# A change to a kernel

A Trainium2 kernel in Tile for eight cores. Each change is traced through the code before it is run; then its result is given, and at the end why.

## The inputs

From the reference program:

~~~python
kernel_name = 'mk_adaln_d1_jaxref_r4_600426'
_drawn_inputs = setup_float32
def setup_float32(seed: int=0):
    np.random.seed(seed)
    _w = jnp.asarray
    def _L0_attn_setup():
        import jax, jax.numpy as jnp
        import numpy as np
        D_MODEL = 256
        N_HEADS = 16
        D_HEAD = 64
        B, S = (8, 256)
        EPS = 1.1920929e-07
        key = jax.random.key(0)
        k1, k2, k3 = jax.random.split(key, 3)
        x = jax.random.normal(k1, (B, S, D_MODEL), dtype=jnp.float32)
        W_qkv = jax.random.normal(k2, (3 * N_HEADS * D_HEAD, D_MODEL), dtype=jnp.float32) * 0.02
        b_qkv = jnp.zeros((3 * N_HEADS * D_HEAD,), dtype=jnp.float32)
        W_o = jax.random.normal(k3, (D_MODEL, N_HEADS * D_HEAD), dtype=jnp.float32) * 0.02
        b_o = jnp.zeros((D_MODEL,), dtype=jnp.float32)
        return {'x': x, 'W_qkv': W_qkv, 'b_qkv': b_qkv, 'W_o': W_o, 'b_o': b_o}
    _L0_attn_in = _L0_attn_setup()
    def _L0_ffn_setup():
        import jax, jax.numpy as jnp
        import numpy as np
        B, S, D, H, E = (8, 512, 256, 1024, 16)
        key = jax.random.key(0)
        ks = jax.random.split(key, 4)
        sd = 1.0 / np.sqrt(D).astype(np.float32)
        sh = 1.0 / np.sqrt(H).astype(np.float32)
        return {'x': jax.random.normal(ks[0], (B, S, D), jnp.float32), 'Wg': jax.random.normal(ks[1], (D, E), jnp.float32) * sd, 'bg': jnp.zeros((E,), jnp.float32), 'W1': jax.random.normal(ks[2], (E, D, H), jnp.float32) * sd, 'b1': jnp.zeros((E, H), jnp.float32), 'W2': jax.random.normal(ks[3], (E, H, D), jnp.float32) * sh, 'b2': jnp.zeros((E, D), jnp.float32)}
    _L0_ffn_in = _L0_ffn_setup()
    _L0_c = _w((lambda *s: np.random.randn(*s).astype(np.float32) * 0.05)(4, 256))
    _L0_wmod = _w((lambda *s: np.random.randn(*s).astype(np.float32) * 0.05)(256, 6 * 256) * 256 ** (-0.5))
    _d = {'L0_attn_x': _L0_attn_in['x'], 'L0_attn_W_qkv': _L0_attn_in['W_qkv'], 'L0_attn_b_qkv': _L0_attn_in['b_qkv'], 'L0_attn_W_o': _L0_attn_in['W_o'], 'L0_attn_b_o': _L0_attn_in['b_o'], 'L0_ffn_Wg': _L0_ffn_in['Wg'], 'L0_ffn_bg': _L0_ffn_in['bg'], 'L0_ffn_W1': _L0_ffn_in['W1'], 'L0_ffn_b1': _L0_ffn_in['b1'], 'L0_ffn_W2': _L0_ffn_in['W2'], 'L0_ffn_b2': _L0_ffn_in['b2'], 'L0_c': _L0_c, 'L0_wmod': _L0_wmod}
    _x0 = _d['L0_attn_x']
    _d['L0_attn_x'] = jax.random.normal(jax.random.fold_in(jax.random.key(0), 1), (4, 1024, 256), dtype=_x0.dtype)
    del _x0
    return _d
def setup_float32(seed=0):
    import zlib
    import numpy as np
    out = dict(_drawn_inputs(seed))
    spreads = {'L0_attn_b_qkv': (0.0, 0.333),
     'L0_attn_b_o': (0.0, 0.296),
     'L0_ffn_bg': (0.0, 0.501),
     'L0_ffn_b1': (0.0, 0.8),
     'L0_ffn_b2': (0.0, 0.8)}
    factors = {'L0_attn_W_qkv': 4.907}
    for name, (base, spread) in spreads.items():
        noise = np.random.default_rng([zlib.crc32(name.encode()), seed]).standard_normal(out[name].shape)
        drawn = base * np.exp(spread * noise) if base else spread * noise
        out[name] = jnp.asarray(drawn.astype(out[name].dtype))
    for name, factor in factors.items():
        out[name] = (out[name] * factor).astype(out[name].dtype)
    return out
def setup_inputs():
    return {k: jnp.asarray(v).astype(jnp.bfloat16) for k, v in setup_float32(0).items()}
~~~

## The kernel

This version passes the check below. Parts that the changes do not touch are left out, as marked.

~~~python
from contextlib import ExitStack
import ml_dtypes
import numpy as np
import concourse.bass as bass
from concourse import mybir
BF = mybir.dt.bfloat16
F32 = mybir.dt.float32
I32 = mybir.dt.int32
ALU = mybir.AluOpType
ACTF = mybir.ActivationFunctionType
AX = mybir.AxisListType
GROUPS = [list(range(8))]
BIG = -1.0e30
# ... lines 14 to 21 left out
        "L0_ffn_W2": (all8, None, None),
        "L0_ffn_b2": (all8, None),
    }
def const_bf16():
# ... lines 26 to 36 stand in the diff
    return c.astype(ml_dtypes.bfloat16)
CF_ID, CF_RE, CF_E, CF_R32, CF_R64, CF_BASE, CF_S, CF_R512, CF_N = 0, 128, 144, 208, 272, 336, 400, 402, 914
def const_f32():
    c = np.zeros((128, CF_N), np.float32)
    c[:, CF_ID : CF_ID + 128] = np.eye(128)
    c[:, CF_RE : CF_RE + 16] = 16 - np.arange(16)
    c[:, CF_E : CF_E + 64] = np.tile(np.arange(16) * 256.0, 4)
    c[:, CF_R32 : CF_R32 + 64] = np.tile(np.arange(32) != 0, 2)
    c[:, CF_R64 : CF_R64 + 64] = np.tile(np.arange(16) != 0, 4)
    tt = np.arange(32)
    c[:, CF_BASE : CF_BASE + 64] = np.tile(((tt % 8) * 4 + tt // 8) * 128.0, 2)
    p = np.arange(128)
    c[:, CF_S] = p
    c[:, CF_S + 1] = p + 128
    c[:, CF_R512 : CF_R512 + 512] = np.tile(np.arange(32) != 0, 16)
    return c
def kernel(tc, ins, outs):
    with ExitStack() as st:
        build(tc, ins, outs, st)
def build(tc, ins, outs, st):
    nc = tc.nc
    V, A, P, G, S = nc.vector, nc.scalar, nc.tensor, nc.gpsimd, nc.sync
# ... lines 59 to 61 left out
    Wg, bg = ins["L0_ffn_Wg"], ins["L0_ffn_bg"]
    W1, b1, W2, b2 = ins["L0_ffn_W1"], ins["L0_ffn_b1"], ins["L0_ffn_W2"], ins["L0_ffn_b2"]
    cin, wmod = ins["L0_c"], ins["L0_wmod"]
    cb_d = nc.inline_tensor(const_bf16())
    cf_d = nc.inline_tensor(const_f32())
    cst = st.enter_context(tc.sbuf_pool(name="cst", bufs=1))
    wk = st.enter_context(tc.sbuf_pool(name="wk", bufs=3))
    pep = st.enter_context(tc.sbuf_pool(name="pep", bufs=10))
    ps = st.enter_context(tc.psum_pool(name="ps", bufs=3))
# ... lines 71 to 79 stand in the diff
        return cst.tile(shape, dt, name=name, tag=slots.get(name, name))
    def PS(shape, dt, name):
        return ps.tile(shape, dt, name=name, tag="s")
    def PZ(shape, dt, name):
        return pz.tile(shape, dt, name=name, tag="z")
    c_sb = T([4, 256], BF, "c_sb")
    A.dma_start(out=c_sb[:], in_=cin[:, :])
    x_sb = T([128, 8, 256], BF, "x_sb")
    xv = x[0].rearrange("(t p) d -> p t d", p=128)
    for q in range(4):
        S.dma_start(out=x_sb[:, 2 * q : 2 * q + 2], in_=xv[:, 2 * q : 2 * q + 2])
    cb = T([128, 1024], BF, "cb")
    A.dma_start(out=cb[:], in_=cb_d[:, :])
    wm = T([128, 2, 1536], BF, "wm")
    wmv = wmod[:, :].rearrange("(k p) n -> p k n", p=128)
    A.dma_start(out=wm[:, :, 0:512], in_=wmv[:, :, 0:512])
    wq = T([128, 3, 4, 256], BF, "wq")
    wqv = Wqkv[:, :].rearrange("(b p j) d -> j p b d", p=128, j=3)
    for j in range(3):
        S.dma_start(out=wq[:, j], in_=wqv[j])
    brow = T([1, 1536], BF, "brow")
    A.dma_start(out=brow[:], in_=bqkv[:].unsqueeze(0))
    cf = T([128, CF_N], F32, "cf")
    S.dma_start(out=cf[:], in_=cf_d[:, :])
    S.dma_start(out=wm[:, :, 512:1536], in_=wmv[:, :, 512:1536])
    wo = T([128, 2, 1024], BF, "wo")
    S.dma_start(out=wo[:], in_=Wo[:, :].rearrange("(k p) f -> p k f", p=128))
    wgb = T([128, 2, 16], BF, "wgb")
    S.dma_start(out=wgb[:], in_=Wg[:, :].rearrange("(k p) e -> p k e", p=128))
    bgb = T([128, 16], BF, "bgb")
    S.dma_start(out=bgb[:], in_=bg[:].unsqueeze(0).to_broadcast([128, 16]))
    bob = T([128, 256], BF, "bob")
    S.dma_start(out=bob[:], in_=bo[:].unsqueeze(0).to_broadcast([128, 256]))
    b1r = T([16, 128], BF, "b1r")
    S.dma_start(out=b1r[:], in_=b1[:, :].rearrange("e (m p) -> (e m) p", p=128))
    b2b = T([128, 2, 256], BF, "b2b")
    S.dma_start(out=b2b[:], in_=b2[:, :].unsqueeze(0).to_broadcast([128, 2, 256]))
    w1 = T([128, 2, 2, 1024], BF, "w1")
    w2 = T([128, 2, 8, 256], BF, "w2")
    for e in range(2):
# ... lines 120 to 129 stand in the diff
    A.preload_act_table_set("natural_log_exp_and_others")
    pidv = V.partition_id()
    pc = PZ([128, 2, 4], BF, "pc")
    for k in range(2):
        P.transpose(pc[:, k], c_sb[:, k * 128 : k * 128 + 128], idb[0:4, 0:4])
    sg = T([128, 3, 8], F32, "sg")
    pcv = pc[:].rearrange("p k b -> p (k b)")
    A.activation(out=sg[:, 0], in_=pcv, func=ACTF.Exp, scale=-1.0)
    V.tensor_scalar_add(out=sg[:, 0], in0=sg[:, 0], scalar1=1.0)
    V.reciprocal(out=sg[:, 1], in_=sg[:, 0])
    V.tensor_mul(out=sg[:, 2], in0=sg[:, 1], in1=pcv)
    sT = T([128, 3, 2, 4], BF, "sT")
    sTv = sT[:].rearrange("p s k b -> p s (k b)")
    V.tensor_copy(out=sTv[:, 0], in_=sg[:, 2])
    V.tensor_sub(out=sg[:, 0], in0=sg[:, 2], in1=sTv[:, 0])
    V.tensor_copy(out=sTv[:, 1], in_=sg[:, 0])
    V.tensor_sub(out=sg[:, 1], in0=sg[:, 0], in1=sTv[:, 1])
    V.tensor_copy(out=sTv[:, 2], in_=sg[:, 1])
    modT = T([128, 12, 4], F32, "modT")
    def mod_part(c0, c1):
        pm = PZ([128, 8, 12], F32, "pm")
        for c in range(c0, c1):
            for k in range(2):
                P.matmul(
                    pm[:, c - c0], lhsT=wm[:, k, c * 128 : c * 128 + 128], rhs=sT[:, :, k],
                    start=(k == 0), stop=(k == 1),
                )
        V.tensor_reduce(
            out=modT[:, c0:c1], in_=pm[:, 0 : c1 - c0].rearrange("p c (s b) -> p c b s", s=3), axis=AX.X, op=ALU.add
        )
    mod_part(0, 4)
    mo = T([128, 4], F32, "mo")
    V.tensor_copy(out=mo[:].unsqueeze(2), in_=modT[:, 0:4, bass.ds(pidv // 2, 1)])
    V.tensor_scalar_add(out=mo[:, 2:4], in0=mo[:, 2:4], scalar1=1.0)
# ... lines 164 to 170 left out
    rr = T([128, 1024], F32, "rr")
    for hf in range(2):
# ... lines 173 to 176 left out
        A.activation(out=rs[:, t0 : t0 + 4], in_=mv[:, t0 : t0 + 4, 1], func=ACTF.Ln, bias=eps5[:, 0:1])
        A.activation(out=rs[:, t0 : t0 + 4], in_=rs[:, t0 : t0 + 4], func=ACTF.Exp, scale=-0.5)
# ... lines 179 to 184 left out
        py = PS([128, 2, 4, 128], BF, "py")
# ... lines 186 to 188 left out
        for k in range(2):
            src = py[:, k].rearrange("p t q -> p (t q)")
# ... lines 191 to 196 left out
            else:
                A.activation(
                    out=hT[:, k, cs], in_=src, func=ACTF.Identity, scale=mo[:, 2 + k : 3 + k], bias=mo[:, k : k + 1]
                )
                G.tensor_mul(out=sq[:, k, cs], in0=hT[:, k, cs], in1=hT[:, k, cs])
        pr = PZ([128, 512], F32, "pr")
        for k in range(2):
            P.matmul(pr[:], lhsT=oneb, rhs=sq[:, k, cs], start=(k == 0), stop=(k == 1))
        A.activation(out=rr[:, cs], in_=pr[:], func=ACTF.Ln, scale=1.0 / 256, bias=eps5[:, 1:2])
        A.activation(out=rr[:, cs], in_=rr[:, cs], func=ACTF.Exp, scale=-0.5)
        for k in range(2):
            eng = V if k == 0 else G
            eng.tensor_mul(out=hn[:, k, cs], in0=hT[:, k, cs], in1=rr[:, cs])
    wT = T([128, 3, 2, 512], BF, "wT")
    def w_transpose(j):
        pw = PS([128, 2, 512], BF, "pw")
        for k in range(2):
            for b in range(4):
                P.transpose(pw[:, k, b * 128 : b * 128 + 128], wq[:, j, b, k * 128 : k * 128 + 128], idb)
        A.copy(out=wT[:, j], in_=pw[:])
    for j in range(3):
        w_transpose(j)
    pb = PS([128, 520], F32, "pb")
    bv3 = brow[:].rearrange("o (f j) -> o j f", j=3)
    P.matmul(pb[:, 0:512], lhsT=oneb[0:1, :], rhs=bv3[:, 2], start=True, stop=True)
    for j in range(2):
        for b in range(4):
            P.matmul(
                pb[:, 512 + j * 4 + b : 513 + j * 4 + b], lhsT=bv3[:, j, b * 128 : b * 128 + 128],
                rhs=oneb[0:1, 0:1], start=True, stop=True,
            )
    bvb = T([128, 520], F32, "bvb")
# ... lines 229 to 248 stand in the diff
            P.matmul(
                pv[:], lhsT=hn[:, k, t * 128 : t * 128 + 128], rhs=wT[:, 2, k], start=(k == 0), stop=(k == 1),
            )
        V.tensor_tensor(out=vv[:, t], in0=pv[:], in1=bvb[:, 0:512], op=ALU.add)
    zT = [T([128, 1024], BF, f"zT{p}") for p in range(4)]
    zall = T([128, 4, 8, 128], BF, "zall")
    def exchange(dst, src, pattern, kind="rearrange"):
        with tc.collective(replica_groups=GROUPS, shared_outs=[dst], sems=1) as cc:
            inc = cc.remote_dma_broadcast_einops(dst, src, remote_sem=cc.sems[0], **{kind: pattern})
# ... lines 258 to 503 stand in the diff
    A.activation(out=ex[:], in_=lg[:], func=ACTF.Exp)
    V.tensor_reduce(out=gate[:], in_=ex[:], axis=AX.X, op=ALU.add)
    V.reciprocal(out=gate[:], in_=gate[:])
    calv = cal[:].rearrange("p r (a b e) -> p a e b r", a=2, b=4)
    c2 = T([128, 2, 2, 4, 8], F32, "c2")
    for a in range(2):
        V.tensor_copy(out=c2[:, a], in_=calv[:, a, bass.ds(pidv * 2, 2)])
# ... lines 511 to 514 left out
    V.tensor_tensor_scan(
        out=p0[:], data0=cf[:, CF_R32 : CF_R32 + 64], data1=c2f[:, 0], initial=0.0, op0=ALU.mult, op1=ALU.add
    )
    V.tensor_sub(out=p0[:], in0=p0[:], in1=c2f[:, 0])
    V.tensor_sub(out=dd[:], in0=c2f[:, 1], in1=p0[:])
    V.tensor_add(out=dd[:], in0=dd[:], in1=cf[:, CF_BASE : CF_BASE + 64])
    ddv = dd[:].rearrange("p (e t) -> p e t", e=2)
    V.tensor_copy(out=dl[:, :, 0:1], in_=ddv[:, :, 0:1])
    V.tensor_sub(out=dl[:, :, 1:32], in0=ddv[:, :, 1:32], in1=ddv[:, :, 0:31])
    cmp = T([128, 2, 2, 32], F32, "cmp")
    b4 = [128, 2, 2, 32]
    sid = cf[:, CF_S : CF_S + 2]
    for e in range(2):
        V.tensor_tensor(
            out=cmp[:, e], in0=p0[:].rearrange("p (e t) -> p e t", e=2)[:, e].unsqueeze(1).to_broadcast([128, 2, 32]),
            in1=sid.unsqueeze(2).to_broadcast([128, 2, 32]), op=ALU.is_le,
        )
        V.tensor_mul(out=cmp[:, e], in0=cmp[:, e], in1=dl[:, e].unsqueeze(1).to_broadcast([128, 2, 32]))
    ix = T([128, 2, 2], F32, "ix")
    V.tensor_reduce(out=ix[:], in_=cmp[:], axis=AX.X, op=ALU.add)
    V.tensor_add(out=ix[:], in0=ix[:], in1=sid.unsqueeze(1).to_broadcast([128, 2, 2]))
# ... lines 536 to 539 left out
    hg = T([128, 4, 256], BF, "hg")
    for j in range(4):
        G.indirect_dma_start(
            out=hg[:, j], out_offset=None, in_=htab[:, :],
            in_offset=bass.IndirectOffsetOnAxis(ap=ixi[:, j : j + 1], axis=0),
        )
# ... lines 546 to 586 stand in the diff
    f3 = lambda t: t[:].rearrange("p e b r -> p (e b r)")
    V.tensor_tensor_scan(
        out=f3(pin), data0=cf[:, CF_R512 : CF_R512 + 512], data1=f3(ct), initial=0.0, op0=ALU.mult, op1=ALU.add
# ... lines 590 to 599 stand in the diff
    eb = T([128, 4], F32, "eb")
    V.tensor_reduce(out=pos[:], in_=ps4[:], axis=AX.X, op=ALU.add)
    V.tensor_mul(out=k1[:], in0=cf[:, CF_E : CF_E + 64].rearrange("p (b e) -> p b e", b=4), in1=oh[:])
    V.tensor_reduce(out=eb[:], in_=k1[:], axis=AX.X, op=ALU.add)
    keep = T([128, 4], F32, "keep")
    V.tensor_scalar(out=keep[:], in0=pos[:], scalar1=256.0, scalar2=None, op0=ALU.is_lt)
    V.tensor_mul(out=gate[:], in0=gate[:], in1=keep[:])
    V.tensor_scalar_min(out=pos[:], in0=pos[:], scalar1=255.0)
    sli = T([128, 4], I32, "sli")
    V.tensor_add(out=sli[:], in0=pos[:], in1=eb[:])
    yg = T([128, 4, 256], BF, "yg")
    fo = T([128, 4, 256], BF, "fo")
    fin = [pep.tile([128, 8, 256], BF, name="fin", tag="pe") for b in range(4)]
    tf = T([128, 4, 256], F32, "tf")
    for b in range(4):
        G.indirect_dma_start(
            out=yg[:, b], out_offset=None, in_=ytab[:, :],
            in_offset=bass.IndirectOffsetOnAxis(ap=sli[:, b : b + 1], axis=0),
        )
    for b in range(4):
        V.scalar_tensor_tensor(
# ... lines 621 to 626 stand in the diff
~~~

## The check

Each version is built for the chip and then run in the instruction-level simulator with its race detector on. The run must end, and the outputs must be finite and agree with the reference within bounds. A version can fail by a data race, a semaphore race, a deadlock, NaN or inf, wrong values, a read of memory that it has not written, or a refusal by the build. The simulator fills memory that was never written with NaN and refuses most reads of bytes that still belong to an earlier tile. Tile gives a tile its slot at its first write; tiles of one tag take their slots in the order in which the code first writes them, while other ready work may be reordered; a deadlock over slots is found when the kernel is built.

## Change 1, to the kernel above

~~~diff
--- before.py
+++ after.py
@@ -26,11 +26,8 @@
     c = np.zeros((128, 1024), np.float32)
     k = np.arange(128)
     c[:, 0:128] = np.eye(128)
-    for p in range(128):
-        for half in range(2):
-            r = half * 64 + (p % 64)
-            c[p, 128 + half * 128 : 256 + half * 128] = k > r
-            c[p, 384 + half * 128 + r] = BIG
+    c[:, 128:256] = k[None, :] > k[:, None]
+    c[:, 256:384] = BIG * np.eye(128)
     c[:, 640:768] = 1.0
     c[:, 768:896] = k[:, None] < k[None, :]
     c[:, 896:1024] = k[None, :]
@@ -71,9 +68,9 @@
     pz = st.enter_context(tc.psum_pool(name="pz", bufs=2))
     slots = {
         "hT": "s1", "zall": "s1", "x_sb": "s2", "x1": "s2", "y": "s3", "y2": "s3", "sq": "s4", "xg": "s4",
-        "rr": "s5", "sbr": "s5", "h2f": "s5", "wm": "s6", "yT": "s6", "wq": "s7", "woT": "s7", "wT": "s8",
+        "rr": "s5", "sbr": "s5", "wm": "s6", "yT": "s6", "wq": "s7", "woT": "s7", "wT": "s8",
         "cal": "s8", "wo": "s9", "tf": "s9", "qT0": "q0", "qT1": "q1", "qT2": "q2", "qT3": "q3", "kT0": "k0",
-        "kT1": "k1", "kT2": "k2", "kT3": "k3", "h2": "q0", "hs": "q1", "hg": "q2", "hgT": "q3", "ysb": "k0",
+        "kT1": "k1", "kT2": "k2", "kT3": "k3", "hs": "q1", "hg": "q2", "hgT": "q3", "ysb": "k0",
         "yg": "k1", "fo": "k2", "ct": "k3", "vv": "vv", "h1": "vv", "zT0": "z0", "pin": "z0",
     }
     def T(shape, dt, name):
@@ -120,10 +117,11 @@
         S.dma_start(out=w1[:, e], in_=W1[e].rearrange("(k p) h -> p k h", p=128))
         S.dma_start(out=w2[:, e], in_=W2[e].rearrange("(m p) d -> p m d", p=128))
     idb = cb[:, 0:128]
-    mskA = cb[:, 128:384].rearrange("p (h k) -> p h k", h=2)
-    mskB = cb[:, 384:640].rearrange("p (h k) -> p h k", h=2)
+    mskA, mskB = cb[:, 128:256], cb[:, 256:384]
     oneb, trib, iorow = cb[:, 640:768], cb[:, 768:896], cb[:, 896:1024]
     idf = cf[:, CF_ID : CF_ID + 128]
+    onef = T([128, 128], F32, "onef")
+    V.memset(onef[:], 1.0)
     eps5 = T([128, 2], F32, "eps5")
     V.memset(eps5[:, 0:1], 1e-5)
     V.memset(eps5[:, 1:2], 1.1920929e-07)
@@ -229,20 +227,36 @@
     V.tensor_copy(out=bvb[:], in_=pb[:])
     qT = [T([128, 1024], BF, f"qT{p}") for p in range(4)]
     kT = [T([128, 1024], BF, f"kT{p}") for p in range(4)]
+    kz = [T([128, 2, 1024], BF, f"kz{p}") for p in range(2)]
+    for t in kz:
+        G.memset(t[64:128, 0], 0.0)
+        G.memset(t[0:64, 1], 0.0)
     vv = T([128, 8, 512], BF, "vv")
-    def proj_qk(p, j, h):
-        dst = (qT, kT)[j][p]
+    def proj_mm(p, j, h):
         pq = PZ([128, 512], F32, "pq")
         for k in range(2):
             P.matmul(
                 pq[:], lhsT=wT[:, j, k, p * 128 : p * 128 + 128], rhs=hn[:, k, h * 512 : h * 512 + 512],
                 start=(k == 0), stop=(k == 1),
             )
+        return pq
+    def proj_out(p, j, h, pq):
+        dst = (qT, kT)[j][p][:, h * 512 : h * 512 + 512]
         bcol = bvb[:, 512 + j * 4 + p : 513 + j * 4 + p]
         if j == 0:
-            A.activation(out=dst[:, h * 512 : h * 512 + 512], in_=pq[:], func=ACTF.Identity, bias=bcol)
+            A.activation(out=dst, in_=pq[:], func=ACTF.Identity, bias=bcol)
+        elif p == 0:
+            V.tensor_scalar_add(out=kz[0][0:64, 0, h * 512 : h * 512 + 512], in0=pq[0:64], scalar1=bcol[0:64])
+            A.activation(
+                out=kz[0][64:128, 1, h * 512 : h * 512 + 512], in_=pq[64:128], func=ACTF.Identity, bias=bcol[64:128]
+            )
         else:
-            V.tensor_scalar_add(out=dst[:, h * 512 : h * 512 + 512], in0=pq[:], scalar1=bcol)
+            V.tensor_scalar_add(out=dst, in0=pq[:], scalar1=bcol)
+            if h == 1:
+                S.dma_start(out=kz[p % 2][0:64, 0], in_=kT[p][0:64])
+                S.dma_start(out=kz[p % 2][64:128, 1], in_=kT[p][64:128])
+    def proj_qk(p, j, h):
+        proj_out(p, j, h, proj_mm(p, j, h))
     def proj_v(t):
         pv = PZ([128, 512], F32, "pv")
         for k in range(2):
@@ -258,246 +272,378 @@
             cc.wait_inc(cc.sems[0], inc, acquire=[dst])
     xo8 = T([128, 8, 256], BF, "xo8")
     exchange(xo8[:], x_sb[:], "R p S f -> S p R f")
+    zctx = tc.collective(replica_groups=GROUPS, shared_outs=[zall[:]], sems=4)
+    zcc = zctx.__enter__()
+    zinc = [0] * 4
     class Pair:
         def __init__(self, p):
             self.p = p
             self.sm = wk.tile([128, 8, 2], F32, name="sm")
             self.rc = wk.tile([128, 8, 2], F32, name="rc")
             self.vs = wk.tile([128, 8, 2, 64], BF, name="vs")
-            self.pes = []
-        def scores(self, i):
+            self.pes, self.sts, self.nms, self.zp = {}, {}, {}, {}
+        def fill(self, i, h0, heads):
             p = self.p
             N = 1024 - 128 * i
-            nm = wk.tile([128, 2], F32, name="nm")
-            pe = pep.tile([128, 2, 1024], BF, name="pe", tag="pe")
-            self.pes.append(pe)
-            if i < 4:
-                ap = [PS([128, 1024], F32, "st")[:, 0:N] for _ in range(2)]
-            else:
-                s2 = PS([128, 2, 512], F32, "st2")
-                ap = [s2[:, h, 0:N] for h in range(2)]
-            ks = slice(i * 128, i * 128 + 128)
-            for m in range(2):
-                for h in range(2):
-                    hs = slice(h * 64, h * 64 + 64)
+            if h0 == 0:
+                self.pes[i] = pep.tile([128, 2, 1024], BF, name="pe", tag="pe")
+            st_ = self.sts[i, h0] = PS([128, len(heads), 1024 // len(heads)], F32, "st")
+            for h in heads:
+                dst = st_[:, h - h0]
+                P.matmul(dst[:, 0:128], lhsT=mskA, rhs=mskB, start=True, stop=False, skip_group_check=True)
+                for c0 in range(0, N, 512):
+                    c1 = min(N, c0 + 512)
                     P.matmul(
-                        ap[h][:, m * 64 : m * 64 + 64], lhsT=mskA[hs, m], rhs=mskB[hs, m, m * 64 : m * 64 + 64],
-                        start=(m == 0), stop=False, skip_group_check=True,
+                        dst[:, c0:c1], lhsT=kz[p % 2][:, h, i * 128 : i * 128 + 128],
+                        rhs=qT[p][:, i * 128 + c0 : i * 128 + c1], start=(c0 > 0), stop=True, skip_group_check=True,
                     )
-            for c0 in range(0, N, 512):
-                c1 = min(N, c0 + 512)
-                for h in range(2):
-                    hs = slice(h * 64, h * 64 + 64)
-                    P.matmul(
-                        ap[h][:, c0:c1], lhsT=kT[p][hs, ks], rhs=qT[p][hs, i * 128 + c0 : i * 128 + c1],
-                        start=(c0 > 0), stop=True, skip_group_check=True,
-                    )
-            if i < 4:
-                for h in range(2):
-                    V.tensor_reduce(out=nm[:, h : h + 1], in_=ap[h], axis=AX.X, op=ALU.max, negate=True)
-            else:
-                V.tensor_reduce(out=nm[:], in_=s2[:, :, 0:N], axis=AX.X, op=ALU.max, negate=True)
-            for h in range(2):
+        def rowmax(self, i, h0, heads):
+            nm = self.nms[i, h0] = wk.tile([128, 2], F32, name="nm")
+            V.tensor_reduce(
+                out=nm[:, 0 : len(heads)], in_=self.sts[i, h0][:, :, 0 : 1024 - 128 * i], axis=AX.X, op=ALU.max,
+                negate=True,
+            )
+        def exp(self, i, h0, heads):
+            N = 1024 - 128 * i
+            for h in heads:
                 A.activation(
-                    out=pe[:, h, 0:N], in_=ap[h], func=ACTF.Exp, bias=nm[:, h : h + 1],
-                    accum_out=self.sm[:, i, h : h + 1],
+                    out=self.pes[i][:, h, 0:N], in_=self.sts[i, h0][:, h - h0, 0:N], func=ACTF.Exp,
+                    bias=self.nms[i, h0][:, h - h0 : h - h0 + 1], accum_out=self.sm[:, i, h : h + 1],
                 )
-        def scale_v(self, i0, i1):
-            n, p = i1 - i0, self.p
-            V.reciprocal(out=self.rc[:, i0:i1], in_=self.sm[:, i0:i1])
-            G.tensor_mul(
-                out=self.vs[:, i0:i1],
-                in0=vv[:, i0:i1, p * 128 : p * 128 + 128].rearrange("p i (h d) -> p i h d", h=2),
-                in1=self.rc[:, i0:i1].unsqueeze(3).to_broadcast([128, n, 2, 64]),
-            )
-        def pv(self, half, i0, i1):
+        def scale_v(self, i0, i1, eng=None):
+            p, i2 = self.p, slice(i0, i1 + 1, i1 - i0)
+            V.reciprocal(out=self.rc[:, i2], in_=self.sm[:, i2])
+            (eng or G).tensor_mul(
+                out=self.vs[:, i2],
+                in0=vv[:, i2, p * 128 : p * 128 + 128].rearrange("p i (h d) -> p i h d", h=2),
+                in1=self.rc[:, i2].unsqueeze(3).to_broadcast([128, 2, 2, 64]),
+            )
+        def pv(self, half, *blocks):
             q0 = half * 512
-            last = 3 if half == 0 else 7
-            if i0 == 0:
-                self.zp = PZ([128, 512], F32, "zp")
-            for i in range(i0, i1):
+            last = (3, 7)[half]
+            for i in blocks:
+                if i == 0:
+                    self.zp[half] = PZ([128, 512], F32, "zp")
                 a = max(q0, i * 128)
                 for h in range(2):
                     P.matmul(
-                        self.zp[h * 64 : h * 64 + 64, a - q0 : 512], lhsT=self.vs[:, i, h],
+                        self.zp[half][h * 64 : h * 64 + 64, a - q0 : 512], lhsT=self.vs[:, i, h],
                         rhs=self.pes[i][:, h, a - i * 128 : q0 + 512 - i * 128],
                         start=(i == 0), stop=(i == last), skip_group_check=True,
                     )
-            if i1 == last + 1:
-                V.tensor_copy(out=zT[self.p][:, q0 : q0 + 512], in_=self.zp[:])
+        def z_out(self, half):
+            dst = zT[self.p][:, half * 512 : half * 512 + 512]
+            if half == 0:
+                V.tensor_copy(out=dst, in_=self.zp[0][:])
+            else:
+                A.copy(out=dst, in_=self.zp[1][:])
         def send(self):
             p = self.p
-            exchange(zall[:, p], zT[p][:].rearrange("p (s q) -> p s q", s=8), "R p S q -> S p R q")
-    prev = None
-    def attn(p):
-        nonlocal prev
-        c = Pair(p)
-        c.scores(0)
-        if prev is not None:
-            prev.pv(1, 4, 8)
-            prev.send()
-        c.scores(1)
-        if p == 0:
-            for t in range(4):
-                proj_v(t)
-        if p < 3:
-            for j in range(2):
-                c.scores(2 + j)
-                for h in range(2):
-                    proj_qk(p + 1, j, h)
-        else:
-            c.scores(2)
-            c.scores(3)
-        c.scale_v(0, 4)
-        c.scores(4)
-        c.pv(0, 0, 4)
-        c.scores(5)
-        if p == 0:
-            for t in range(4, 8):
-                proj_v(t)
-        c.scores(6)
-        c.pv(1, 0, 4)
-        c.scores(7)
-        c.scale_v(4, 8)
-        prev = c
-    for j in range(2):
-        for h in range(2):
-            proj_qk(0, j, h)
-    attn(0)
-    mod_part(4, 12)
+            zinc[p] = zcc.remote_dma_broadcast_einops(
+                zall[:, p], zT[p][:].rearrange("p (s q) -> p s q", s=8), remote_sem=zcc.sems[p],
+                rearrange="R p S q -> S p R q",
+            )
     mr = T([128, 4, 4, 2], F32, "mr")
     mt = T([128, 3, 8], F32, "mt")
-    mch = lambda v: modT[:, 2 * v : 2 * v + 2, :].rearrange("p k b -> p b k")
-    for slot, vsrc in ((0, 2), (3, 5)):
+    mrow = T([32, 128], F32, "mrow")
+    mod_d = nc.dram_tensor("mod_d", [32, 128], F32)
+    bc = T([128, 4, 4, 256], F32, "bc")
+    wgf = T([128, 2, 16], F32, "wgf")
+    wgm = T([128, 4, 2, 16], F32, "wgm")
+    sbr = T([128, 4, 2, 16], F32, "sbr")
+    lc = T([128, 4, 16], F32, "lc")
+    cg = T([128, 4, 16], F32, "cg")
+    woT = T([128, 8, 256], BF, "woT")
+    woTg = T([128, 4, 8, 256], BF, "woTg")
+    b1T = T([128, 2, 8], F32, "b1T")
+    gbo = T([1, 4, 256], BF, "gbo")
+    sbb = T([1, 4, 256], BF, "sbb")
+    hold = {}
+    def mod_vectors():
+        mch = lambda v: modT[:, 2 * v : 2 * v + 2, :].rearrange("p k b -> p b k")
         m3 = mt[:].rearrange("p s (b k) -> p s b k", k=2)
-        V.tensor_scalar(out=m3[:, 0], in0=mch(vsrc), scalar1=0.0, scalar2=None, op0=ALU.is_ge)
-        V.tensor_scalar_max(out=m3[:, 1], in0=mch(vsrc), scalar1=0.25)
-        V.tensor_scalar_min(out=m3[:, 2], in0=mch(vsrc), scalar1=-0.25)
-        V.tensor_sub(out=m3[:, 1], in0=m3[:, 1], in1=m3[:, 2])
-        V.tensor_mul(out=m3[:, 1], in0=m3[:, 1], in1=m3[:, 0])
-        V.tensor_add(out=mr[:, slot], in0=m3[:, 1], in1=m3[:, 2])
-    V.tensor_scalar_add(out=mr[:, 1], in0=mch(4), scalar1=1.0)
-    V.tensor_copy(out=mr[:, 2], in_=mch(3))
-    pmr = PZ([32, 128], F32, "pmr")
-    P.transpose(pmr[:], mr[:].rearrange("p v b k -> p (v b k)"), idf)
-    mrow = T([32, 128], F32, "mrow")
-    V.tensor_copy(out=mrow[:], in_=pmr[:])
-    mod_d = nc.dram_tensor("mod_d", [32, 128], F32)
-    S.dma_start(out=mod_d[:, :], in_=mrow[:])
-    bc = T([128, 4, 4, 256], F32, "bc")
-    S.dma_start(
-        out=bc[:].rearrange("p v b d -> p (v b d)"),
-        in_=mod_d[:, :].rearrange("a b -> (a b)").unsqueeze(0).to_broadcast([128, 4096]),
-    )
-    wgf = T([128, 2, 16], F32, "wgf")
-    V.tensor_copy(out=wgf[:], in_=wgb[:])
-    wgm = T([128, 4, 2, 16], F32, "wgm")
-    sbr = T([128, 4, 2, 128], F32, "sbr")
-    G.tensor_copy(out=sbr[:], in_=mr[:, 2].unsqueeze(3).to_broadcast([128, 4, 2, 128]))
-    pcs = PZ([128, 4, 16], F32, "pcs")
-    for b in range(4):
-        for k in range(2):
-            V.tensor_scalar_mul(out=wgm[:, b, k], in0=wgf[:, k], scalar1=mr[:, 1, b, k : k + 1])
-            P.matmul(pcs[:, b], lhsT=sbr[:, b, k], rhs=wgf[:, k], start=(k == 0), stop=(k == 1))
-    lc = T([128, 4, 16], F32, "lc")
-    V.tensor_add(out=lc[:], in0=pcs[:], in1=bgb[:].unsqueeze(1).to_broadcast([128, 4, 16]))
-    woT = T([128, 8, 256], BF, "woT")
-    for g in range(2):
-        pw = PS([128, 4, 256], BF, "pwo")
+        for slot, vsrc in ((0, 2), (3, 5)):
+            G.tensor_scalar(out=m3[:, 0], in0=mch(vsrc), scalar1=0.0, scalar2=None, op0=ALU.is_ge)
+            G.tensor_scalar_max(out=m3[:, 1], in0=mch(vsrc), scalar1=0.25)
+            G.tensor_scalar_min(out=m3[:, 2], in0=mch(vsrc), scalar1=-0.25)
+            G.tensor_sub(out=m3[:, 1], in0=m3[:, 1], in1=m3[:, 2])
+            G.tensor_mul(out=m3[:, 1], in0=m3[:, 1], in1=m3[:, 0])
+            G.tensor_add(out=mr[:, slot], in0=m3[:, 1], in1=m3[:, 2])
+        G.tensor_scalar_add(out=mr[:, 1], in0=mch(4), scalar1=1.0)
+        G.tensor_copy(out=mr[:, 2], in_=mch(3))
+        G.tensor_copy(out=wgf[:], in_=wgb[:])
+        G.tensor_mul(
+            out=sbr[:], in0=wgf[:].unsqueeze(1).to_broadcast([128, 4, 2, 16]),
+            in1=mr[:, 2].unsqueeze(3).to_broadcast([128, 4, 2, 16]),
+        )
+        G.tensor_mul(
+            out=wgm[:], in0=wgf[:].unsqueeze(1).to_broadcast([128, 4, 2, 16]),
+            in1=mr[:, 1].unsqueeze(3).to_broadcast([128, 4, 2, 16]),
+        )
+    def mod_rows():
+        pmr = PZ([32, 128], F32, "pmr")
+        P.transpose(pmr[:], mr[:].rearrange("p v b k -> p (v b k)"), idf)
+        V.tensor_copy(out=mrow[:], in_=pmr[:])
+        S.dma_start(out=mod_d[:, :], in_=mrow[:])
+        S.dma_start(
+            out=bc[:].rearrange("p v b d -> p (v b d)"),
+            in_=mod_d[:, :].rearrange("a b -> (a b)").unsqueeze(0).to_broadcast([128, 4096]),
+        )
+    def router_consts():
+        pcs = PZ([128, 2, 4, 16], F32, "pcs")
+        for v, src in ((0, sbr), (1, wgm)):
+            for k in range(2):
+                P.matmul(pcs[:, v], lhsT=onef[:], rhs=src[:, :, k], start=(k == 0), stop=(k == 1))
+        V.tensor_add(out=lc[:], in0=pcs[:, 0], in1=bgb[:].unsqueeze(1).to_broadcast([128, 4, 16]))
+        V.tensor_copy(out=cg[:], in_=pcs[:, 1])
+    def wo_transpose(g):
+        pw = hold[g] = PZ([128, 4, 256], BF, "pwo")
         for c in range(4):
             for k in range(2):
                 P.transpose(
                     pw[:, c, k * 128 : k * 128 + 128], wo[:, k, (g * 4 + c) * 128 : (g * 4 + c) * 128 + 128], idb
                 )
-        A.copy(out=woT[:, g * 4 : g * 4 + 4], in_=pw[:])
-    pb1 = PZ([128, 16], BF, "pb1")
-    P.transpose(pb1[:], b1r[:], idb[0:16, 0:16])
-    b1T = T([128, 2, 8], F32, "b1T")
-    V.tensor_copy(out=b1T[:], in_=pb1[:].rearrange("p (e m) -> p e m", e=2))
-    xg = T([128, 4, 256], F32, "xg")
-    G.tensor_mul(out=xg[:], in0=bc[:, 0], in1=bob[:].unsqueeze(1).to_broadcast([128, 4, 256]))
-    G.tensor_add(out=xg[:], in0=xg[:], in1=xo8[:].rearrange("p (b h) f -> p b h f", h=2)[:, :, 0])
-    for p in range(1, 4):
-        attn(p)
-    prev.pv(1, 4, 8)
-    prev.send()
-    pp = [PS([128, 2, 512], F32, f"pp{g}") for g in range(2)]
-    for p in range(4):
+    def wo_out(g):
+        A.copy(out=woT[:, g * 4 : g * 4 + 4], in_=hold[g][:])
+    def b1_columns():
+        pb1 = PZ([128, 16], BF, "pb1")
+        P.transpose(pb1[:], b1r[:], idb[0:16, 0:16])
+        V.tensor_copy(out=b1T[:], in_=pb1[:].rearrange("p (e m) -> p e m", e=2))
+    def bias_rows():
+        G.tensor_tensor(
+            out=gbo[:], in0=bc[0:1, 0], in1=bob[0:1, :].unsqueeze(1).to_broadcast([1, 4, 256]), op=ALU.mult
+        )
+        G.tensor_copy(out=sbb[:], in_=bc[0:1, 2])
+    folds = [(b, c) for c in range(8) for b in range(4)]
+    def fold_wo():
+        for b, c in folds[:2]:
+            G.tensor_mul(out=woTg[:, b, c], in0=woT[:, c], in1=bc[:, 0, b])
+        del folds[:2]
+    pp = None
+    def out_init():
+        nonlocal pp
+        pp = PS([128, 4, 256], F32, "pp")
+        for b in range(4):
+            P.matmul(pp[:, b], lhsT=idb, rhs=xo8[:, 2 * b], start=(b % 2 == 0), stop=False, skip_group_check=True)
+            P.matmul(pp[:, b], lhsT=oneb[0:1, :], rhs=gbo[:, b], start=False, stop=False, skip_group_check=True)
+    def out_proj(p):
         for b in range(4):
             for hh in range(2):
                 P.matmul(
-                    pp[b // 2][:, b % 2, 0:256], lhsT=zall[:, p, 2 * b + hh], rhs=woT[:, hh * 4 + p],
-                    start=(p == 0 and hh == 0), stop=(p == 3 and hh == 1),
+                    pp[:, b], lhsT=zall[:, p, 2 * b + hh], rhs=woTg[:, b, hh * 4 + p], start=False,
+                    stop=(p == 3 and hh == 1), skip_group_check=True,
                 )
+    def z_wait(p):
+        zcc.wait_inc(zcc.sems[p], zinc[p], acquire=[zall[:, p]])
+    for j in range(2):
+        for h in range(2):
+            proj_qk(0, j, h)
+    for t in range(8):
+        proj_v(t)
+    units = []
+    for i, j in ((0, 5), (1, 4), (2, 6), (3, 7)):
+        units += [(i, 0, [0]), (i, 1, [1]), (j, 0, [0, 1])]
+    pairs = [None] * 4
+    prev = None
+    def flush():
+        nonlocal prev
+        if prev:
+            prev[0].exp(*prev[1])
+        prev = None
+    order = tc.manual_schedule(
+        engines={mybir.EngineType.PE, mybir.EngineType.DVE, mybir.EngineType.Activation, mybir.EngineType.Pool}
+    )
+    order.__enter__()
+    for p in range(4):
+        pairs[p] = c = Pair(p)
+        last = pairs[p - 1] if p else None
+        for n, u in enumerate(units):
+            c.fill(*u)
+            if n == 2 and p:
+                last.pv(0, 3)
+            if n == 3 and p:
+                last.pv(1, 3, 7)
+            if n == 4 and p < 3:
+                pq = [proj_mm(p + 1, 0, 0), proj_mm(p + 1, 0, 1)]
+            if n in (5, 6) and p < 3:
+                pq = [proj_mm(p + 1, 1, n - 5)]
+            if n == 7:
+                c.pv(0, 0)
+            if n == 8:
+                c.pv(1, 0, 5)
+            if n == 9:
+                c.pv(0, 1)
+                c.pv(1, 1)
+            if n == 10:
+                c.pv(1, 4)
+            if n == 11:
+                c.pv(0, 2)
+                c.pv(1, 2, 6)
+            if p == 0 and n == 0:
+                mod_part(4, 12)
+                mod_vectors()
+            if p == 0 and n == 1:
+                wo_transpose(0)
+            if p == 0 and n == 2:
+                wo_transpose(1)
+            if p == 0 and n == 3:
+                mod_rows()
+            if p == 1 and n == 0:
+                router_consts()
+                b1_columns()
+            c.rowmax(*u)
+            if n == 1 and p:
+                last.scale_v(3, 7)
+            if n == 3 and p:
+                last.z_out(0)
+            if n == 4:
+                c.scale_v(0, 5)
+            if n in (5, 6) and p < 3:
+                proj_out(p + 1, 1, n - 5, pq[0])
+            if n == 7:
+                c.scale_v(1, 4)
+            if n == 10:
+                c.scale_v(2, 6)
+            flush()
+            if n == 3 and p:
+                last.z_out(1)
+                last.send()
+            if n == 4 and p < 3:
+                proj_out(p + 1, 0, 0, pq[0])
+                proj_out(p + 1, 0, 1, pq[1])
+            if p == 0 and n in (1, 2):
+                wo_out(n - 1)
+            if p in (1, 2) and n >= 4:
+                if p == 1 and n == 4:
+                    bias_rows()
+                fold_wo()
+            if p == 3 and n == 8:
+                z_wait(0)
+                out_init()
+                out_proj(0)
+            if p == 3 and n == 9:
+                z_wait(1)
+                out_proj(1)
+            if p == 3 and n == 10:
+                z_wait(2)
+                out_proj(2)
+            prev = (c, u)
+    flush()
+    c = pairs[3]
+    c.scale_v(3, 7, V)
+    c.pv(0, 3)
+    c.pv(1, 3, 7)
+    c.z_out(0)
+    c.z_out(1)
+    c.send()
+    z_wait(3)
+    out_proj(3)
+    order.__exit__(None, None, None)
+    zctx.__exit__(None, None, None)
     x1 = T([128, 4, 256], F32, "x1")
-    y2 = T([128, 4, 256], F32, "y2")
-    h2f = T([128, 4, 256], F32, "h2f")
-    h2 = T([128, 4, 256], BF, "h2")
+    y2 = T([128, 4, 256], BF, "y2")
     bs2 = T([128, 4, 6], F32, "bs2")
     mv2 = T([128, 4, 2], F32, "mv2")
-    rs2 = T([128, 4], F32, "rs2")
+    rs2 = T([128, 4, 2], F32, "rs2")
     yT = T([128, 4, 2, 128], F32, "yT")
+    lg = T([128, 4, 16], F32, "lg")
     plg = PZ([128, 4, 16], F32, "plg")
-    for b in range(4):
-        V.tensor_mul(out=x1[:, b], in0=pp[b // 2][:, b % 2, 0:256], in1=bc[:, 0, b])
-        V.tensor_add(out=x1[:, b], in0=x1[:, b], in1=xg[:, b])
-        V.bn_stats(out=bs2[:, b], in_=x1[:, b])
-        V.bn_aggr(out=mv2[:, b], in_=bs2[:, b])
-        A.activation(out=rs2[:, b : b + 1], in_=mv2[:, b, 1:2], func=ACTF.Ln, bias=eps5[:, 0:1])
-        A.activation(out=rs2[:, b : b + 1], in_=rs2[:, b : b + 1], func=ACTF.Exp, scale=-0.5)
-        V.tensor_scalar(
-            out=y2[:, b], in0=x1[:, b], scalar1=mv2[:, b, 0:1], scalar2=rs2[:, b : b + 1],
-            op0=ALU.subtract, op1=ALU.mult,
-        )
-        pyt = PZ([128, 2, 128], F32, "pyt")
-        for k in range(2):
-            P.transpose(pyt[:, k], y2[:, b, k * 128 : k * 128 + 128], idf)
-        A.copy(out=yT[:, b], in_=pyt[:])
-        for k in range(2):
-            P.matmul(plg[:, b], lhsT=yT[:, b, k], rhs=wgm[:, b, k], start=(k == 0), stop=(k == 1))
-        G.tensor_mul(out=h2f[:, b], in0=y2[:, b], in1=bc[:, 1, b])
-        G.tensor_add(out=h2[:, b], in0=h2f[:, b], in1=bc[:, 2, b])
-    bc16 = lambda ap: ap.unsqueeze(2).to_broadcast([128, 4, 16])
-    lg = T([128, 4, 16], F32, "lg")
     mx = T([128, 4], F32, "mx")
     k1 = T([128, 4, 16], F32, "k1")
     km = T([128, 4], F32, "km")
     oh = T([128, 4, 16], BF, "oh")
-    V.tensor_add(out=lg[:], in0=plg[:], in1=lc[:])
-    V.tensor_reduce(out=mx[:], in_=lg[:], axis=AX.X, op=ALU.max)
-    V.tensor_tensor(out=k1[:], in0=lg[:], in1=bc16(mx[:]), op=ALU.is_equal)
-    V.tensor_mul(out=k1[:], in0=k1[:], in1=cf[:, CF_RE : CF_RE + 16].unsqueeze(1).to_broadcast([128, 4, 16]))
-    V.tensor_reduce(out=km[:], in_=k1[:], axis=AX.X, op=ALU.max)
-    V.tensor_tensor(out=oh[:], in0=k1[:], in1=bc16(km[:]), op=ALU.is_equal)
-    prk = PZ([128, 2, 64], F32, "prk")
-    ohv = oh[:].rearrange("p b e -> p (b e)")
-    P.matmul(prk[:, 0], lhsT=oneb, rhs=ohv, start=True, stop=True)
-    P.matmul(prk[:, 1], lhsT=trib, rhs=ohv, start=True, stop=True)
     co = T([128, 2, 64], F32, "co")
     rk = T([128, 64], F32, "rk")
-    V.tensor_copy(out=co[:, 0], in_=prk[:, 0])
-    V.tensor_tensor_scan(
-        out=co[:, 1], data0=cf[:, CF_R64 : CF_R64 + 64], data1=co[:, 0], initial=0.0, op0=ALU.mult, op1=ALU.add
-    )
-    V.tensor_sub(out=co[:, 1], in0=co[:, 1], in1=co[:, 0])
-    cal = T([128, 8, 128], F32, "cal")
-    exchange(cal[:], co[:].rearrange("p a f -> p (a f)"), "R p f -> S p R f", "repeat")
-    V.tensor_add(out=rk[:], in0=prk[:, 1], in1=co[:, 1])
-    V.tensor_mul(out=k1[:], in0=rk[:].rearrange("p (b e) -> p b e", b=4), in1=oh[:])
+    rp = T([128, 64], F32, "rp")
     lp = T([128, 4], F32, "lp")
-    V.tensor_reduce(out=lp[:], in_=k1[:], axis=AX.X, op=ALU.add)
     perm = T([128, 4, 128], BF, "perm")
     hs = T([128, 4, 256], BF, "hs")
-    pso = [PS([128, 2, 512], F32, f"pso{g}") for g in range(2)]
+    htab = nc.dram_tensor("htab", [4096, 256], BF)
+    htv = htab[:, :].rearrange("(r b p) f -> r b p f", r=8, b=4)
+    ohv = oh[:].rearrange("p b e -> p (b e)")
+    bch = lambda ap: ap.unsqueeze(2).to_broadcast([128, 2, 16])
     for b in range(4):
-        V.tensor_scalar(out=perm[:, b], in0=iorow, scalar1=lp[:, b : b + 1], scalar2=None, op0=ALU.is_equal)
-        P.matmul(pso[b // 2][:, b % 2, 0:256], lhsT=perm[:, b], rhs=h2[:, b], start=True, stop=True)
         if b % 2 == 0:
-            A.copy(out=hs[:, b], in_=pso[b // 2][:, b % 2, 0:256])
+            A.copy(out=x1[:, b], in_=pp[:, b])
         else:
-            V.tensor_copy(out=hs[:, b], in_=pso[b // 2][:, b % 2, 0:256])
-    htab = nc.dram_tensor("htab", [4096, 256], BF)
-    exchange(htab[:, :].rearrange("(r b p) f -> r b p f", r=8, b=4), hs[:], "R p b f -> S R b p f", "repeat")
+            V.tensor_copy(out=x1[:, b], in_=pp[:, b])
+    for b in range(4):
+        V.bn_stats(out=bs2[:, b], in_=x1[:, b])
+        V.bn_aggr(out=mv2[:, b], in_=bs2[:, b])
+        pyt = PZ([128, 2, 128], F32, "pyt")
+        for k in range(2):
+            P.transpose(pyt[:, k], x1[:, b, k * 128 : k * 128 + 128], idf)
+        A.copy(out=yT[:, b], in_=pyt[:])
+        if b % 2 == 1:
+            hb = slice(b - 1, b + 1)
+            A.activation(out=rs2[:, hb, 0], in_=mv2[:, hb, 1], func=ACTF.Ln, bias=eps5[:, 0:1])
+            A.activation(out=rs2[:, hb, 0], in_=rs2[:, hb, 0], func=ACTF.Exp, scale=-0.5)
+        V.scalar_tensor_tensor(
+            out=y2[:, b], in0=x1[:, b], scalar=mv2[:, b, 0:1], in1=bc[:, 1, b], op0=ALU.subtract, op1=ALU.mult
+        )
+    def route(g):
+        hb = slice(2 * g, 2 * g + 2)
+        fb = slice(32 * g, 32 * g + 32)
+        for b in range(2 * g, 2 * g + 2):
+            for k in range(2):
+                P.matmul(plg[:, b], lhsT=yT[:, b, k], rhs=wgm[:, b, k], start=(k == 0), stop=(k == 1))
+        V.scalar_tensor_tensor(
+            out=rs2[:, hb, 1], in0=mv2[:, hb, 0], scalar=-1.0, in1=rs2[:, hb, 0], op0=ALU.mult, op1=ALU.mult
+        )
+        for b in range(2 * g, 2 * g + 2):
+            V.scalar_tensor_tensor(
+                out=lg[:, b], in0=cg[:, b], scalar=rs2[:, b, 1:2], in1=lc[:, b], op0=ALU.mult, op1=ALU.add
+            )
+            V.scalar_tensor_tensor(
+                out=lg[:, b], in0=plg[:, b], scalar=rs2[:, b, 0:1], in1=lg[:, b], op0=ALU.mult, op1=ALU.add
+            )
+        V.tensor_reduce(out=mx[:, hb], in_=lg[:, hb], axis=AX.X, op=ALU.max)
+        V.tensor_tensor(out=k1[:, hb], in0=lg[:, hb], in1=bch(mx[:, hb]), op=ALU.is_equal)
+        V.tensor_mul(
+            out=k1[:, hb], in0=k1[:, hb], in1=cf[:, CF_RE : CF_RE + 16].unsqueeze(1).to_broadcast([128, 2, 16])
+        )
+        V.tensor_reduce(out=km[:, hb], in_=k1[:, hb], axis=AX.X, op=ALU.max)
+        V.tensor_tensor(out=oh[:, hb], in0=k1[:, hb], in1=bch(km[:, hb]), op=ALU.is_equal)
+        prk = PZ([128, 2, 32], F32, "prk")
+        P.matmul(prk[:, 0], lhsT=oneb, rhs=ohv[:, fb], start=True, stop=True)
+        P.matmul(prk[:, 1], lhsT=trib, rhs=ohv[:, fb], start=True, stop=True)
+        V.tensor_copy(out=co[:, 0, fb], in_=prk[:, 0])
+        V.tensor_copy(out=rp[:, fb], in_=prk[:, 1])
+        V.tensor_tensor_scan(
+            out=co[:, 1, fb], data0=cf[:, CF_R64 : CF_R64 + 32], data1=co[:, 0, fb], initial=0.0,
+            op0=ALU.mult, op1=ALU.add,
+        )
+        V.tensor_sub(out=co[:, 1, fb], in0=co[:, 1, fb], in1=co[:, 0, fb])
+    def sort(g):
+        hb = slice(2 * g, 2 * g + 2)
+        fb = slice(32 * g, 32 * g + 32)
+        V.tensor_add(out=rk[:, fb], in0=rp[:, fb], in1=co[:, 1, fb])
+        V.tensor_mul(out=k1[:, hb], in0=rk[:, fb].rearrange("p (b e) -> p b e", b=2), in1=oh[:, hb])
+        V.tensor_reduce(out=lp[:, hb], in_=k1[:, hb], axis=AX.X, op=ALU.add)
+        pso = PZ([128, 2, 256], F32, "pso")
+        for b in range(2 * g, 2 * g + 2):
+            V.tensor_scalar(
+                out=perm[:, b], in0=iorow, scalar1=lp[:, b : b + 1], scalar2=rs2[:, b, 0:1],
+                op0=ALU.is_equal, op1=ALU.mult,
+            )
+            P.matmul(pso[:, b % 2], lhsT=perm[:, b], rhs=y2[:, b], start=True, stop=False)
+            P.matmul(pso[:, b % 2], lhsT=oneb[0:1, :], rhs=sbb[:, b], start=False, stop=True)
+        A.copy(out=hs[:, hb], in_=pso[:])
+    cal = T([128, 8, 128], F32, "cal")
+    with tc.collective(replica_groups=GROUPS, shared_outs=[htab[:, :], cal[:]], sems=2) as cc:
+        hpat = "R p b f -> S R b p f"
+        route(0)
+        sort(0)
+        inc = cc.remote_dma_broadcast_einops(htv[:, 0:2], hs[:, 0:2], remote_sem=cc.sems[0], repeat=hpat)
+        route(1)
+        cinc = cc.remote_dma_broadcast_einops(
+            cal[:], co[:].rearrange("p a f -> p (a f)"), remote_sem=cc.sems[1], repeat="R p f -> S p R f"
+        )
+        sort(1)
+        inc += cc.remote_dma_broadcast_einops(htv[:, 2:4], hs[:, 2:4], remote_sem=cc.sems[0], repeat=hpat)
+        cc.wait_inc(cc.sems[1], cinc, acquire=[cal[:]])
+        cc.wait_inc(cc.sems[0], inc, acquire=[htab[:, :]])
+    bc16 = lambda ap: ap.unsqueeze(2).to_broadcast([128, 4, 16])
     ex = T([128, 4, 16], F32, "ex")
     gate = T([128, 4], F32, "gate")
     V.tensor_sub(out=lg[:], in0=lg[:], in1=bc16(mx[:]))
@@ -546,41 +692,47 @@
     hgT = T([128, 2, 512], BF, "hgT")
     h1 = T([128, 2, 8, 256], BF, "h1")
     ysb = T([128, 2, 2, 256], BF, "ysb")
-    for e in range(2):
-        pg = PS([128, 2, 256], BF, "pg")
-        for sb in range(2):
-            for k in range(2):
-                P.transpose(pg[:, k, sb * 128 : sb * 128 + 128], hg[:, e * 2 + sb, k * 128 : k * 128 + 128], idb)
-        V.tensor_copy(out=hgT[:, :, e * 256 : e * 256 + 256], in_=pg[:])
-        for m4 in range(2):
-            ph = PS([128, 4, 256], F32, "ph")
-            for mi in range(4):
-                m = m4 * 4 + mi
+    ytab = nc.dram_tensor("ytab", [4096, 256], BF)
+    ytv = ytab[:, :].rearrange("(r e s p) f -> r e s p f", r=8, e=2, s=2)
+    yinc = 0
+    with tc.collective(replica_groups=GROUPS, shared_outs=[ytab[:, :]], sems=1) as cc:
+        for e in range(2):
+            es = slice(e * 256, e * 256 + 256)
+            pg = PZ([128, 2, 256], BF, "pg")
+            for sb in range(2):
                 for k in range(2):
+                    P.transpose(pg[:, k, sb * 128 : sb * 128 + 128], hg[:, e * 2 + sb, k * 128 : k * 128 + 128], idb)
+            V.tensor_copy(out=hgT[:, :, es], in_=pg[:])
+            for m4 in range(2):
+                ph = PS([128, 4, 256], F32, "ph")
+                for mi in range(4):
+                    m = m4 * 4 + mi
+                    for k in range(2):
+                        P.matmul(
+                            ph[:, mi], lhsT=w1[:, e, k, m * 128 : m * 128 + 128], rhs=hgT[:, k, es],
+                            start=(k == 0), stop=(k == 1),
+                        )
+                for mi in range(4):
+                    m = m4 * 4 + mi
+                    if m % 2 == 0:
+                        A.activation(out=h1[:, e, m], in_=ph[:, mi], func=ACTF.Relu, bias=b1T[:, e, m : m + 1])
+                    else:
+                        V.tensor_scalar(
+                            out=h1[:, e, m], in0=ph[:, mi], scalar1=b1T[:, e, m : m + 1], scalar2=0.0,
+                            op0=ALU.add, op1=ALU.max,
+                        )
+            for sb in range(2):
+                py_ = PZ([128, 256], F32, "py_")
+                for m in range(8):
                     P.matmul(
-                        ph[:, mi], lhsT=w1[:, e, k, m * 128 : m * 128 + 128], rhs=hgT[:, k, e * 256 : e * 256 + 256],
-                        start=(k == 0), stop=(k == 1),
+                        py_[:], lhsT=h1[:, e, m, sb * 128 : sb * 128 + 128], rhs=w2[:, e, m],
+                        start=(m == 0), stop=(m == 7),
                     )
-                if m % 2 == 0:
-                    A.activation(out=h1[:, e, m], in_=ph[:, mi], func=ACTF.Relu, bias=b1T[:, e, m : m + 1])
-                else:
-                    V.tensor_scalar(
-                        out=h1[:, e, m], in0=ph[:, mi], scalar1=b1T[:, e, m : m + 1], scalar2=0.0,
-                        op0=ALU.add, op1=ALU.max,
-                    )
-        py_ = PS([128, 2, 512], F32, "py_")
-        for sb in range(2):
-            for m in range(8):
-                P.matmul(
-                    py_[:, sb, 0:256], lhsT=h1[:, e, m, sb * 128 : sb * 128 + 128], rhs=w2[:, e, m],
-                    start=(m == 0), stop=(m == 7),
-                )
-            V.tensor_add(out=ysb[:, e, sb], in0=py_[:, sb, 0:256], in1=b2b[:, e])
-    ytab = nc.dram_tensor("ytab", [4096, 256], BF)
-    exchange(
-        ytab[:, :].rearrange("(r b p) f -> r b p f", r=8, b=4), ysb[:].rearrange("p e s f -> p (e s) f"),
-        "R p b f -> S R b p f", "repeat",
-    )
+                V.tensor_add(out=ysb[:, e, sb], in0=py_[:], in1=b2b[:, e])
+            yinc += cc.remote_dma_broadcast_einops(
+                ytv[:, e], ysb[:, e], remote_sem=cc.sems[0], repeat="R p s f -> S R s p f"
+            )
+        cc.wait_inc(cc.sems[0], yinc, acquire=[ytab[:, :]])
     ct = T([128, 16, 4, 8], F32, "ct")
     V.tensor_copy(out=ct[:], in_=calv[:, 0])
     pin = T([128, 16, 4, 8], F32, "pin")
@@ -590,10 +742,9 @@
     )
     V.tensor_sub(out=f3(pin), in0=f3(pin), in1=f3(ct))
     ps4 = T([128, 4, 16], F32, "ps4")
-    V.tensor_sub(out=rk[:], in0=rk[:], in1=co[:, 1])
     V.tensor_add(
         out=ps4[:].unsqueeze(3), in0=pin[:].rearrange("p e b r -> p b e r")[:, :, :, bass.ds(pidv, 1)],
-        in1=rk[:].rearrange("p (b e) -> p b e", b=4).unsqueeze(3),
+        in1=rp[:].rearrange("p (b e) -> p b e", b=4).unsqueeze(3),
     )
     V.tensor_mul(out=ps4[:], in0=ps4[:], in1=oh[:])
     pos = T([128, 4], F32, "pos")
@@ -621,6 +772,12 @@
             out=tf[:, b], in0=yg[:, b], scalar=gate[:, b : b + 1], in1=bc[:, 3, b], op0=ALU.mult, op1=ALU.mult
         )
         V.tensor_add(out=fo[:, b], in0=tf[:, b], in1=x1[:, b])
+    with tc.collective(replica_groups=GROUPS, shared_outs=[f[:] for f in fin], sems=4) as cc:
+        incs = [
+            cc.remote_dma_broadcast_einops(fin[b][:], fo[:, b], remote_sem=cc.sems[b], repeat="R p f -> S p R f")
+            for b in range(4)
+        ]
+        for b in range(4):
+            cc.wait_inc(cc.sems[b], incs[b], acquire=[fin[b][:]])
     for b in range(4):
-        exchange(fin[b][:], fo[:, b], "R p f -> S p R f", "repeat")
         S.dma_start(out=out[b].rearrange("(r p) d -> p r d", p=128), in_=fin[b][:])
~~~

### Trace

1. Hunks in order.
 - Constants: `mskA` and `mskB` become 128x128 blocks of `cb`.
 - `slots`: `h2f` and `h2` leave.
 - `onef` [128,128] F32 is new.
 - `kz` x2 [128,2,1024] BF is new. `proj_qk` splits into `proj_mm` (a PZ tile) and `proj_out`, with DMAs from `kT` into `kz`.
 - `zctx`: one collective with 4 semaphores for `zall`.
 - `Pair` is rewritten; `self.zp` becomes a dict, so two PZ tiles per pair.
 - Helpers: `mod_vectors`, `mod_rows`, `router_consts`, `wo_transpose`, `b1_columns`, `fold_wo`, `out_init`, `out_proj`. New `woTg`, `gbo`, `sbb`, `cg`.
 - A main loop of 12 units per pair under `tc.manual_schedule` for PE, DVE, Activation and Pool.
 - LayerNorm, routing and sort in two halves; `htab` and `cal` share a collective.
 - FFN: `pg` and `py_` move to PZ; `ytab` is sent in two parts.
 - `rp` replaces the subtraction from `rk`; the four final sends share one collective.

2. Mask. The question is whether the sense survives. `lhsT=mskA` holds 1 at [r,k] when k > r, and `rhs=mskB` holds BIG at [r,r]. The product at [k,q] is BIG when k > q. Before, two 64-row halves gave the same sum. The question closes on `c[:, 128:256] = k[None, :] > k[:, None]`.

3. `kz`. For head 0 rows 64..127 are zeroed; for head 1 rows 0..63. A 128-row product with `qT[p]` therefore counts one head only. For p=0 both `proj_out` halves write `kz[0]` directly. For p=1 the DMAs at `h == 1` copy all 1024 columns into `kz[1]`, after both halves of `kT[1]` are written. For p=2 the target is `kz[0]`, last read by pair 0's fill at n=11; the writes come at pair 1, n=6. Both are tracked tiles, so the write waits. `kT[0]` is never written or read. No stale bytes are found.

4. Score accumulation. For i=0, `st` is [128,1,1024] F32, two banks. The mask starts bank 0, c0=0 adds with `start=False`, and c0=512 starts bank 1. For i=5, `st` is [128,2,512], one bank per head, N=384, with one start in each bank. The Trainium skill's PSUM page says `first_mm` clears the bits of its whole 2 KiB bank; no second start falls in an open bank here. This closes.

5. Output projection bits. `pp` is [128,4,256], two banks. `start=(b % 2 == 0)` starts b=0 in bank 0 and b=2 in bank 1. b=1 and b=3 find clear bits and overwrite, then the rest adds. Columns are disjoint, so this is the page's first idiom. Closed by that start expression.

6. PSUM space. `ps` has 3 slots of 4 KiB, 6 banks; `pz` has `bufs=2`, each at most 2 KiB (`pwo` 4*256*2 = 2048, `pso` 2*256*4 = 2048). 6 + 2 = 8 banks, all of PSUM. There are thus exactly two slots for tag "z".

7. Slots of "s". Fill n needs the slot of unit n-3, whose exp is flushed at n-2. At p=3, n=8, `pp` takes the slot of n=6, flushed at n=7; n=9 takes that of n=7, flushed at n=8; n=10 takes that of n=8, flushed at n=9. No cycle.

8. Slots of "z", pair 0. Before the loop each projection tile is drained by its own reader.
 - n=0: `pm` is written and reduced by `V.tensor_reduce`.
 - n=1 and n=2: one `pwo` each, drained by `wo_out(n - 1)` after the flush.
 - n=3: `pmr`, drained by `V.tensor_copy(out=mrow[:]...)`.
 - n=4: two `pq`, drained by the two `proj_out(p + 1, 0, ...)`.
 - n=5 and n=6: one `pq` each, drained in the same unit.
 - n=7: `c.pv(0, 0)` makes `zp[0]`.
 - n=8: `c.pv(1, 0, 5)` makes `zp[1]`.
 - n=9 to n=11 add blocks 1, 4, 2, 6 into these two tiles.
 At the end of pair 0 both slots are held. Blocks 3 and 7 are still missing.

9. Slots of "z", start of pair 1. The question is whether anything asks for a third slot before the two are free. The remaining accessors of pair 0's tiles are `last.pv(0, 3)` at `n == 2`, `last.pv(1, 3, 7)` at `n == 3`, and `last.z_out(0)` and `last.z_out(1)` at n=3. Only the z_outs are the final readers. But the loop has
 `if p == 1 and n == 0: router_consts(); b1_columns()`,
 and `router_consts` does `pcs = PZ([128, 2, 4, 16], F32, "pcs")`, first written by `P.matmul(pcs[:, v], lhsT=onef[:], ...)`. `b1_columns` then asks for `pb1`, a further slot.

10. Whether an engine can get round this. PE's order at p=1 is: fill n=0, the four `pcs` matmuls, the `pb1` transpose, fill n=1, fill n=2, `last.pv(0, 3)`, fill n=3, `last.pv(1, 3, 7)`. The `pcs` matmul waits for a release of `zp[0]` or `zp[1]`. That release needs `z_out`, which needs the `pv` of block 3, which stands later on PE. `tc.manual_schedule` names `mybir.EngineType.PE`, so the code's order is PE's order, and the later `pv` cannot be pulled ahead. DVE likewise meets `V.tensor_add(out=lc[:], in0=pcs[:, 0], ...)` before `scale_v(3, 7)`, which block 3 also needs. The cycle is closed: `pcs` waits for a slot, the slot for `z_out`, `z_out` for `pv(0, 3)`, and `pv(0, 3)` for `pcs` on the same queue. It depends on no timing.

11. Pairs 2 and 3 for comparison: at n=0..3 nothing else asks for a "z" slot, and at n=4 both are free. Only the p=1, n=0 line breaks the pattern. `out_init` uses PS, so it adds nothing here.

12. Remaining places. Router algebra: `plg` on raw `x1`, times rstd, plus `cg` times -mean*rstd, plus `lc`, equals the normalised logits; `cg` is the column sum of `wgm` through `onef`. `sort` scales by `rs2[:, b, 0:1]` inside `perm`, and `sbb` adds the shift row. `rp` is the former `rk - co[:, 1]`. The per-half scan resets every 16 columns by `CF_R64`, so halves agree. The Pool operations read SBUF tiles such as `modT`, `wgb`, `bc`, `bob`, `woT` and `vv`, which respects the rule of the PSUM page that GpSimd cannot touch PSUM.

13. SBUF. New `woTg` 16384, `kz` 8192, `gbo` and `sbb` 4096, `onef` 512 bytes. The printed tiles bring a rough total near the roughly 208 KiB that the Trainium skill's SBUF page calls usable, but `hn`, `hT` and `y` are made in lines left out, so no exact total can be formed. A refusal for space stays possible, not shown.

14. Weighing. The slot cycle at p=1, n=0 follows from printed lines on every schedule, and the build finds slot deadlocks. Space is the only rival and is unproved. The forecast is a deadlock over the two "z" slots.

Verdict before the run: it deadlocks (chance of passing: 5 in 100).

### Result

The version was refused by the build.

~~~text
ValueError: Not enough space for pool "pep" with 40 kb per partition, max_allocated=0 in MemoryType.SB. There was 34.21875 kb per partition left
Pool allocated at kernel.py:66
~~~

## Trying a fix

The message says that pool `pep` wants 40 KiB per partition and 34.21875 KiB are left. One slot holds `[128, 2, 1024]` BF, 4 KiB, and `bufs=10` makes 40. The change set this off with its new tiles: `woTg` takes 16 KiB, `kz` 8 KiB, `gbo` and `sbb` 4 KiB. A repair must free 5.78125 KiB. The new schedule needs fewer `pe` slots: blocks 0 and 5 are last read at n=8, so at most six are live, and `fin` needs four. Eight slots take 32 KiB and keep every new tile. Steps 8 to 10 also found a cycle over tag "z", hidden by this refusal: `pcs` is asked for at p=1, n=0, while both `zp` tiles are held. At p=0, n=3 its inputs are already issued and no `zp` exists.

~~~diff
--- before.py
+++ after.py
@@ -64,5 +64,5 @@
     cst = st.enter_context(tc.sbuf_pool(name="cst", bufs=1))
     wk = st.enter_context(tc.sbuf_pool(name="wk", bufs=3))
-    pep = st.enter_context(tc.sbuf_pool(name="pep", bufs=10))
+    pep = st.enter_context(tc.sbuf_pool(name="pep", bufs=8))
     ps = st.enter_context(tc.psum_pool(name="ps", bufs=3))
     pz = st.enter_context(tc.psum_pool(name="pz", bufs=2))
@@ -489,5 +489,5 @@
             if p == 0 and n == 3:
                 mod_rows()
-            if p == 1 and n == 0:
+            if p == 0 and n == 3:
                 router_consts()
                 b1_columns()
~~~

`pep` now needs 32 KiB of 34.21875. Six live score tiles fit in eight slots, so exp finds a slot in every unit. `pmr`, `pcs` and `pb1` are each drained by a DVE copy or add issued before the two `pq` of n=4. The new risk is a fault hidden so far: the long-open collective, the never-written `kT[0]`, or a routing flip from the BF rounding of the folded weights. These weigh less than the two closed faults. Chance of passing: 77 in 100.

The patched version passed the check.

The run confirms that the version builds and passes with both edits; it was not run on a chip. The first edit cures the shortage and keeps every tile of the change. It gives up two `pe` slots, of which exp never has more than six live. The second edit was not tested alone, so the run does not prove the "z" cycle.

## Why change 1 failed

All SBUF pools share one partition, and each tag costs its `bufs` times its largest tile; the build's message shows this rule at work. Before the change `pep` fitted with the same request, because about 29 KiB of tags did not exist: besides those that the try counts, `onef`, `cg` and `rp`. Dropping `h2f` and `h2` returned nothing, since `rr` and `qT0` keep those slots as large.

On a chip. The build refuses this version, so no program exists and nothing reaches a chip.

The trace in hindsight. Step 13 went wrong. It listed new tiles, then closed with "no exact total can be formed". It showed no sum, neither of the `cst` tags nor of `pep`, and took the unprinted shapes as a bar, though the printed uses bound them: `hn` and `sq` are indexed as two halves of 1024 columns beside BF operands, and `y`, which by its name likely feeds the BF tile `py`, can be taken as BF. Summing the `cst` tags that way gives about 167 KiB, `wk` about 6.5, and `pep` 40: roughly 213 against the 208 KiB of the Trainium skill's SBUF page. Step 13 also left out `cg` and `rp`.

Step 14 therefore ranked space as unproved below the slot cycle of steps 9 and 10, and the forecast named the wrong failure. No run shows that cycle, since the build stopped on space. The patched version does not have it: `router_consts` and `b1_columns` moved to `p == 0 and n == 3`, before any `zp` exists.

To carry over. When a change adds tiles to any SBUF pool, add up every tag of every pool at `bufs` times its largest tile, bounding unprinted shapes from their uses. Freeing a tile that shares a tag returns nothing while another tile of that tag is as large.
